# A change to a kernel

A Trainium2 kernel in raw Bass. Each change is traced through the code before it is run; then its result is given, and at the end why.

## The inputs

From the reference program:

~~~python
kernel_name = 'mk_lm_tower_d1_tok_ids1024_r4_e8c4a8'
~~~

The reference program's inputs, by name, type and shape:

~~~text
x: int32 [1, 2048]
L0_tok_weight: float32 [32000, 256]
L0_attn_w_cq: float32 [256, 96]
L0_attn_g_qnorm: float32 [96]
L0_attn_w_dq_nope: float32 [96, 512]
L0_attn_w_dq_rope: float32 [96, 1024]
L0_attn_w_ckv: float32 [256, 32]
L0_attn_g_kvnorm: float32 [32]
L0_attn_w_dk_nope: float32 [32, 512]
L0_attn_w_dv: float32 [32, 512]
L0_attn_w_krope: float32 [256, 64]
L0_attn_w_imp: float32 [256, 1]
L0_attn_w_selk: float32 [256, 1536]
L0_attn_w_selv: float32 [256, 512]
L0_attn_w_wink: float32 [256, 1536]
L0_attn_w_winv: float32 [256, 512]
L0_attn_w_gate: float32 [256, 3]
L0_attn_w_proj: float32 [512, 256]
L0_ffn_router_w: float32 [8, 256]
L0_ffn_w_gate: float32 [8, 512, 256]
L0_ffn_w_up: float32 [8, 512, 256]
L0_ffn_w_down: float32 [8, 256, 512]
~~~

## The kernel

This version passes the check below. Parts that the changes do not touch are left out, as marked.

~~~python
from contextlib import ExitStack
import concourse.bass as bass
from concourse import mybir
F32 = mybir.dt.float32
F32R = mybir.dt.float32r
BF16 = mybir.dt.bfloat16
I32 = mybir.dt.int32
ALU = mybir.AluOpType
ACT = mybir.ActivationFunctionType
AX = mybir.AxisListType
P = 128
T = 2048
# ... lines 13 to 18 left out
DV = 32
# ... lines 20 to 25 left out
NJ = T // CH
WINDOW, SELECT, LATENT = 0, 1, 2
# ... lines 28 to 40 left out
class Count:
    def __init__(self, eng, sem, base=0, after=None):
        self.eng, self.sem, self.base, self.n, self.after = eng, sem, base, 0, after
# ... lines 44 to 46 left out
    def wait(self):
        self.eng.wait_ge(self.sem, self.base + self.n)
        if self.after is not None:
            self.eng.sem_inc(self.after, 1)
class Signal:
# ... lines 52 to 54 left out
    def prime(self, eng):
        eng.sem_inc(self.sem, self.prime_by)
    def wait(self, eng, t, k):
        eng.wait_ge(self.sem, self.per * t + (self.prime_by - self.per * self.t0 + k - self.k0 + 1))
    def after(self, ins):
        return ins.then_inc(self.sem, 1)
def embed(nc, g, a, x, weight):
# ... lines 62 to 67 left out
    with ExitStack() as ctx:
# ... lines 69 to 90 left out
        def _(sp):
# ... lines 92 to 119 left out
            for n, total in enumerate((32, 32, 64)):
                sp.wait_ge(wst[n], total)
        @block.gpsimd
        def _(pool):
# ... lines 124 to 158 left out
            nc.gpsimd.tensor_tensor(g.wsm_lo[:], wsm[:], g.wsm_hi[:].bitcast(F32), ALU.subtract).then_inc(s["whi"], 1)
            pool.wait_ge(s["whi"], 2)
            nc.gpsimd.tensor_tensor(g.wv_lo[:], wvw[:], g.wv_hi[:].bitcast(F32), ALU.subtract).then_inc(s["whi"], 1)
            for n in range(NG):
# ... lines 163 to 165 left out
                kw = wkw[:, :, n, :]
                nc.gpsimd.tensor_copy(wq_s[k][:, 0, :], wq[:, n, :]).then_inc(s["ws"], 1)
                nc.gpsimd.tensor_copy(wkw_s[k][:, 0], kw).then_inc(s["ws"], 1)
                pool.wait_ge(s["ws"], 4 * n + 1)
                nc.gpsimd.tensor_tensor(wq_s[k][:, 1, :], wq[:, n, :], wq_s[k][:, 0, :].bitcast(F32), ALU.subtract).then_inc(s["ws"], 1)
                pool.wait_ge(s["ws"], 4 * n + 2)
                nc.gpsimd.tensor_tensor(wkw_s[k][:, 1], kw, wkw_s[k][:, 0].bitcast(F32), ALU.subtract).then_inc(s["ws"], 1)
# ... lines 173 to 175 left out
        def _(act):
            act.wait_ge(s["const"], 2)
            nc.scalar.activation(early[:], g.ones[:, 0:1], ACT.Sqrt)
            for n in range(NCHUNK):
# ... lines 180 to 184 left out
                if n == NCHUNK - 4:
                    act.wait_ge(s["wd"], 32)
                    for first in (QL, 0, KVL):
                        nc.scalar.copy(g.wd[first:first + KVL], wd[QL:P]).then_inc(s["wdhi"], 1)
# ... lines 189 to 198 left out
        def _(dve):
            for n in range(NCHUNK):
# ... lines 201 to 203 left out
                if n == NCHUNK - 3:
                    dve.wait_ge(s["wdhi"], 3)
                    nc.vector.tensor_tensor(g.wd[2 * KVL:3 * KVL], wd[QL:P], g.wd[QL:P].bitcast(F32), ALU.subtract).then_inc(s["wdlo"], 1)
# ... lines 207 to 217 left out
            def threshold(j):
# ... lines 219 to 223 left out
                for t in range(4 * j, 4 * j + 4):
                    nc.vector.scalar_tensor_tensor(rows[:, t, :], rows[:, t, :], 1.0, below[:, t, :], ALU.mult, ALU.subtract,
# ... lines 226 to 240 left out
def merge(*streams):
    out = [((n + 0.5) / len(s), k, t) for k, s in enumerate(streams) for n, t in enumerate(s)]
    return [t for _, _, t in sorted(out, key=lambda x: x[:2])]
EARLY = 6
def front_tasks():
    kw = [("kw", j, part) for j in range(NJ) for part in (1, 2)]
    kr = [("kr", j, n) for j in range(NJ) for n in range(2)]
    values = lambda b: [("v", b, t) for t in range(NT)]
    first = [("kw", j, 0) for j in range(NJ)]
    ranks = [("rank", c, 0) for c in range(NT)]
    second = merge(kw[:4] + [("lt", j, 0) for j in range(NJ)] + kr + kw[4:], values(WINDOW))
    half = len(second) // 2
    second = second[:half] + merge(second[half:], ranks[:EARLY])
    third = merge(ranks[EARLY:] + [None] * 4, [("q", j, part) for j in range(NJ) for part in range(3)] + [None] * 4,
                  [("kn", m, j) for m in range(NG) for j in range(NJ)] + values(LATENT))
    return first + second + [t for t in third if t]
TASKS = front_tasks()
# ... lines 258 to 264 stand in the diff
    if kind == "kn" or (kind in ("q", "kw") and part == 0):
        return [(t, 0)]
    if kind in ("q", "kw") and part == 2:
        return [(t, 1), (t, 2)]
    return [(t, 0)] if kind == "kr" and part == 1 else []
MADE = [o for t in TASKS for o in products(t)]
MN = {o: n for n, o in enumerate(MADE)}
# ... lines 272 to 279 stand in the diff
    with ExitStack() as ctx:
        tile = lambda n, s, d=F32: ctx.enter_context(nc.sbuf_tensor(n, s, d))
        uT = tile("uT", [P, KC, T], F32R)
        lat_hi, lat_lo = tile("lat_hi", [P, T], F32R), tile("lat_lo", [P, T], F32R)
        stack = tile("lat_stack", [3 * KVL, T], F32R)
        cos, sin, cos_a, sin_a = g.cos, g.sin, tile("cos_a", [P, T]), tile("sin_a", [P, T])
        row = tile("row_all", [P, T])
        sm = tile("sm", [P, NT, NS])
        ss = tile("lat_ss", [P, 2, NT])
        krot = tile("krot", [P, NT, ROPE])
        var, std, inv2 = tile("var_u", [P, NT]), tile("std_u", [P, NT]), tile("inv2", [P, 1])
        less = tile("less", [P, 2, T], BF16)
        turn_r = less[0:NT, 1, 0:4 * P].bitcast(F32).rearrange("p (n q) -> p n q", q=P)
        equal = tile("equal", [P, 2, P], BF16)
        turned = tile("turned0", [P, 4, CH])
        full = tile("full0", [P, NO, CH])
        st_hi, st_lo = tile("st_hi0", [P, NO, CH], F32R), tile("st_lo0", [P, NO, CH], F32R)
        values = g.scratch[:].rearrange("p n (h t d) -> p n h t d", h=H, d=DV)
# ... lines 298 to 304 stand in the diff
            eng.wait_ge(s["x"], TN[t] + 1)
        def turn_done(eng, n):
            if n >= 0:
# ... lines 308 to 315 stand in the diff
        def _(sp):
            def row_trip(n):
                sp.wait_ge(s["turn_c"], n + 1)
                sp.dma_start(g.row_dram[n:n + 1, :].rearrange("o (t p) -> (o t) p", p=P), turn_r[:, n, :]).then_inc(s[f"row{n}"], 16)
                sp.wait_ge(s[f"row{n}"], 16)
                if n:
                    sp.wait_ge(s["ca"], 2)
                    sp.wait_ge(s["x_dve"], READ_NO["kw", NJ - 1, 0])
                sp.dma_start(row[:], g.row_dram[n:n + 1, :].to_broadcast([P, T])).then_inc(s[f"row{n}_in"], 16)
# ... lines 325 to 331 stand in the diff
                    elif kind == "kr":
                        dst = g.kr_dram[h, :, i * CH:(i + 1) * CH]
                    else:
                        dst = (g.q_dram if kind == "q" else g.kw_dram)[h, 0, r, :, i * CH:(i + 1) * CH]
                    sp.dma_start(dst, half[0:rows_of(o), n % NO, :].bitcast(F32)).then_inc(s[f"st{n % NO}"], 16)
            def store_values(b, half):
                sp.wait_ge(s["x_act"], READ_NO["v", b, 8 * half + 7])
                sp.dma_start(g.v_dram[1 if b == WINDOW else 0, :, :, half * 8 * DV:(half + 1) * 8 * DV].rearrange("h p n -> p h n"),
# ... lines 340 to 345 left out
            for j in range(NJ):
                for n, tab in enumerate((cos_a, sin_a)):
                    sp.dma_start(g.tab_dram[j, :, n * CH:(n + 1) * CH], tab[:, j * CH:(j + 1) * CH]).then_inc(s["tst"], 16)
            for n, t in enumerate(TASKS):
                if n >= 2:
                    for o in products(TASKS[n - 2]):
                        store(o)
                if t == ("q", 0, 0):
                    sp.wait_ge(s["llo"], NJ)
                    for j in range(NJ):
                        for i, half in enumerate((lat_hi, lat_lo)):
# ... lines 357 to 360 left out
            for t in TASKS[-2:]:
                for o in products(t):
# ... lines 363 to 366 left out
            for n in range(NO):
                sp.wait_ge(s[f"st{n}"], 32 * len(range(n, len(MADE), NO)))
        @block.gpsimd
        def _(pool):
            pool.wait_ge(s["row0_in"], 16)
            nc.gpsimd.tensor_tensor(sin_a[:], sin[:], row[:], ALU.mult).then_inc(s["ca"], 1)
            nc.gpsimd.tensor_tensor(cos_a[:], cos[:], row[:], ALU.mult).then_inc(s["ca"], 1)
# ... lines 374 to 379 stand in the diff
                return max(lowered, upto)
            made = 0
            behind = [0, 0]
            for t in TASKS:
                lowered = lower(behind.pop(0))
                if t in TURN_NO:
                    pool.wait_ge(s["turn"], TURN_NO[t] + 1)
                    if t[0] == "kr":
                        sums = [(0, 1, ALU.add)]
                    else:
                        sums = [(0, 2, ALU.subtract), (1, 3, ALU.add)]
                    for o, (x, y, op) in zip(products(t), sums):
                        n, r = MN[o], rows_of(o)
                        full_free(pool, n)
                        nc.gpsimd.tensor_tensor(full[0:r, n % NO, :], turned[0:r, x, :], turned[0:r, y, :], op).then_inc(s["full_pool"], 1)
# ... lines 395 to 401 stand in the diff
                kc, j = divmod(n, NJ)
                if n >= 4:
                    pe.wait_ge(s["ut"], n - 3)
                for q in range(4):
                    last = nc.tensor.transpose(bank[n % 4][:, q * P:(q + 1) * P],
                                               g.U[:, 4 * j + q, kc * P:(kc + 1) * P].bitcast(F32), g.ident[:])
                last.then_inc(s["tr"], 1)
# ... lines 409 to 427 left out
            def count_ranks(c):
                pe.wait_ge(s["less"], c + 1)
                for t in range(NT):
                    last = nc.tensor.matmul(bank[7][:, t:t + 1], less[:, c % 2, t * P:(t + 1) * P], g.ones16[:],
# ... lines 432 to 434 left out
                last.then_inc(s["rank"], 1)
            def ring_task(t):
                kind, i, j = t
                n = TN[t]
                b = bank[n % RING]
                if n >= RING:
                    old = TIMES[n - RING]
                    pe.wait_ge(s[READ_BY[old]], READ_NO[old])
                if kind == "kw":
# ... lines 444 to 448 left out
                elif kind == "v" and i == WINDOW:
# ... lines 450 to 453 left out
                elif kind == "kr":
# ... lines 455 to 458 left out
                elif kind == "lt":
                    pe.wait_ge(s["lat"], 1)
                    for q in range(4):
                        last = nc.tensor.transpose(b[:, q * P:(q + 1) * P], sm[:, 4 * i + q, 0:P], g.ident[:])
                elif kind == "v":
                    pe.wait_ge(s["llo"], NJ)
                    last = nc.tensor.matmul(b[:], stack[:, j * P:(j + 1) * P], g.wd[0:3 * KVL, 0, :], start=True, stop=True)
                elif kind == "kn":
                    pe.wait_ge(s["llo"], NJ)
                    last = nc.tensor.matmul(b[:], g.wd[0:3 * KVL, 1, i * P:(i + 1) * P], stack[:, j * CH:(j + 1) * CH], start=True, stop=True)
                else:
                    pe.wait_ge(s["llo"], NJ)
                    cols = slice(j * P, (j + 1) * P)
                    c = slice(i * CH, (i + 1) * CH)
                    for m, (w, l) in enumerate(((0, lat_hi), (0, lat_lo), (1, lat_hi))):
                        last = nc.tensor.matmul(b[:], g.wq0[:, w, cols], l[0:QL, c], start=(m == 0), stop=(m == 2))
                last.then_inc(s["x"], 1)
            for t in TASKS:
                if t[0] != "rank":
                    ring_task(t)
                elif t[1]:
# ... lines 480 to 482 left out
        def _(act):
            act.wait_ge(s["std"], 1)
            nc.scalar.activation(std[:], var[:], ACT.Sqrt).then_inc(s["rt"], 1)
            for n in range(0, 8, 2):
# ... lines 487 to 490 left out
                nc.scalar.copy(uT[:, kc, j * CH:(j + 1) * CH], bank[n % 4][:]).then_inc(s["ut"], 1)
            act.wait_ge(s["rstd"], 1)
            for t in range(NT):
                act.wait_ge(s["sm"], t + 1)
                nc.scalar.activation(sm[:, t, :], bank[4 + t % 2][:, 0:NS], ACT.Copy, scale=g.rstd[:, t:t + 1]).then_inc(s["smev"], 1)
            raised = 0
            def raise_up(upto):
                for n in range(raised, upto):
                    o = MADE[n]
# ... lines 500 to 507 stand in the diff
                kind, i, j = t
                if n == 3:
                    act.wait_ge(s["ls"], 1)
                    nc.scalar.activation(ss[:], ss[:], ACT.Sqrt).then_inc(s["lrt"], 1)
                b = bank[TN[t] % RING] if t in TN else None
                if kind == "v":
                    half = j // 8
                    x_done(act, t)
                    if i == LATENT and j % 8 == 0:
                        act.wait_ge(g.v_stored[half], 16)
                    nc.scalar.activation(values[:, half, :, j % 8, :], b[:].rearrange("p (h d) -> p h d", h=H), ACT.Copy,
                                         scale=g.rstd[:, j:j + 1] if i == WINDOW else 1.0).then_inc(s["x_act"], 1)
                elif kind == "lt":
                    x_done(act, t)
                    c = slice(i * CH, (i + 1) * CH)
# ... lines 523 to 537 stand in the diff
            v = Count(dve, s["v"])
            v.add(nc.vector.tensor_tensor(inv2[:], g.inv[:], g.inv[:], ALU.mult))
            v.add(nc.vector.tensor_tensor(var[:], g.ksum[:], g.ksum[:], ALU.mult))
            v.wait()
            v.add(nc.vector.scalar_tensor_tensor(var[:], var[:], -1.0 / C, g.nonzero[:], ALU.mult, ALU.add))
            v.wait()
            v.add(nc.vector.tensor_scalar(var[:], var[:], inv2[:, 0:1], 1.0 / C, ALU.mult, ALU.mult))
            v.wait()
# ... lines 546 to 571 left out
            def latent_sums():
# ... lines 573 to 580 left out
                dve.sem_inc(s["ls"], 1)
            def latents():
                dve.wait_ge(s["lrt"], 1)
# ... lines 584 to 588 left out
                nc.vector.tensor_tensor(sm[:, :, 0:P], sm[:, :, 0:P], g.gains[:].unsqueeze(1).to_broadcast([P, NT, P]), ALU.mult).then_inc(s["lat"], 1)
            def compare(c):
# ... lines 591 to 594 left out
                if c >= 2:
                    dve.wait_ge(s["rank"], c - 1)
                v.add(nc.vector.tensor_scalar(less[:, k, 0:n + P], row[:, 0:n + P], sc, None, ALU.is_lt))
                if n + P < T:
                    v.add(nc.vector.tensor_scalar(less[:, k, n + P:T], row[:, n + P:T], sc, None, ALU.is_le))
                v.add(nc.vector.scalar_tensor_tensor(equal[:, k, :], row[:, n:n + P], sc, g.strict[:], ALU.is_equal, ALU.mult))
                v.wait()
                dve.sem_inc(s["less"], 1)
            latent_sums()
            for n, t in enumerate(TASKS):
                kind, i, j = t
                c = slice(i * CH, (i + 1) * CH)
                b = bank[TN[t] % RING] if t in TN else None
# ... lines 608 to 610 left out
                if kind == "rank":
                    compare(i)
                elif kind == "kw" and j == 0:
                    o = MN[t, 0]
                    x_done(dve, t)
                    dve.wait_ge(s["row0_in"], 16)
                    full_free(dve, o)
                    nc.vector.tensor_tensor(full[:, o % NO, :], b[:], row[:, c], ALU.mult).then_inc(s["x_dve"], 1)
                    dve.wait_ge(s["x_dve"], READ_NO[t])
                    dve.sem_inc(s["full_dve"], 1)
                elif kind in ("kw", "q") and j:
                    cs, sn = (cos, sin) if kind == "q" else (cos_a, sin_a)
                    x_done(dve, t)
                    if kind == "kw":
                        dve.wait_ge(s["ca"], 2)
                    if j == 1:
                        turn_done(dve, TURN_NO[kind, i, 2] - 1)
                    nc.vector.tensor_tensor(turned[:, 2 * j - 2, :], b[:], (cs, sn)[j - 1][:, c], ALU.mult)
                    nc.vector.tensor_tensor(turned[:, 2 * j - 1, :], b[:], (sn, cs)[j - 1][:, c], ALU.mult).then_inc(s["x_dve"], 1)
                    if j == 2:
                        dve.wait_ge(s["x_dve"], READ_NO[t])
                        dve.sem_inc(s["turn"], 1)
                elif kind == "kr":
                    x_done(dve, t)
                    if j == 0:
                        turn_done(dve, TURN_NO[kind, i, 1] - 1)
                    nc.vector.tensor_tensor(turned[0:ROPE, j, :], b[0:ROPE, :], (cos, sin)[j][0:ROPE, c], ALU.mult).then_inc(s["x_dve"], 1)
# ... lines 638 to 643 stand in the diff
                    nc.vector.tensor_tensor(lat_lo[:, c], b[:], lat_hi[:, c].bitcast(F32), ALU.subtract).then_inc(s["x_dve"], 1)
                    dve.wait_ge(s["lmid"], i + 1)
                    if i == NJ - 1:
                        dve.wait_ge(s["x_dve"], READ_NO[t])
                        dve.sem_inc(s["llo"], NJ)
            dve.wait_ge(s["gt"], 1)
            v.add(nc.vector.tensor_scalar(g.gates[:], bank[6][:, 0:3], 1.0 / T, None, ALU.mult))
            dve.wait_ge(s["rank"], NT)
            v.add(nc.vector.tensor_copy(g.ranks[:], bank[7][:, 0:NT]))
            v.wait()
def select(nc, g, a):
    with ExitStack() as ctx:
# ... lines 656 to 677 left out
        q_hi, q_lo, kw_hi, kw_lo = (g.head0[0:r, n, :] for n, r in enumerate((QA, DQK, QA, DQK)))
        bank = [ctx.enter_context(nc.psum_tensor(f"s_ps{i}", [P, CH], F32)) for i in range(8)]
        s = {k: nc.alloc_semaphore("s_" + k) for k in
             ("w", "t", "p", "v", "rot", "flag", "run", "pos", "hot", "sel", "selc", "selr", "ks", "ks_read", "rope", "kt", "khi", "klo", "vsc", "vone", "st", "ge", "gx", "c1",
              "q", "kw", "low", "m", "m_read", "part", "nm", "turn", "turn_c", "rows", "ones")}
# ... lines 683 to 686 left out
        def _(sp):
            for n, (half, dram, sem) in enumerate(((q_hi, g.q_dram[0], "q"), (kw_hi, g.kw_dram[0], "kw"), (q_lo, g.q_dram[1], "low"), (kw_lo, g.kw_dram[1], "low"))):
# ... lines 689 to 704 left out
            for r, b in enumerate((WINDOW, SELECT)):
# ... lines 706 to 709 left out
            sp.wait_ge(s["low"], 96)
# ... lines 711 to 713 left out
        def _(pool):
# ... lines 715 to 743 left out
            r.add(nc.gpsimd.tensor_tensor(krt[:, :, NOPE:NOPE + HALF], kt1[:], kt2[:], ALU.subtract))
            r.add(nc.gpsimd.tensor_tensor(krt[:, :, NOPE + HALF:DQK], kt3[:], kt4[:], ALU.add))
            r.wait()
            pool.sem_inc(s["rope"], 1)
            pool.wait_ge(s["vone"], 2)
            r.add(nc.gpsimd.tensor_tensor(g.v_one[:, :, 2 * DV:3 * DV], vs[:], g.v_one[:, :, DV:2 * DV].bitcast(F32), ALU.subtract))
            r.wait()
        @block.tensor
        def _(pe):
            done = 0
            def max_products(n, last):
                for t, c in maxima[n:last]:
# ... lines 756 to 758 left out
                    if n == 0:
                        pe.wait_ge(s["q"], 48)
                        pe.wait_ge(s["kw"], 48)
# ... lines 762 to 804 left out
            nc.tensor.transpose(bank[5][0:2 * NT, 0:P], nm[:], g.ident[:]).then_inc(s["turn"], 1)
        @block.scalar
        def _(act):
# ... lines 808 to 819 left out
            nc.scalar.copy(g.v_one[:, :, DV:2 * DV], vs[:]).then_inc(s["vone"], 1)
            act.wait_ge(s["kt"], 1)
            for n in range(2):
                for r in range(0, P, KEEP):
                    nc.scalar.copy(khi[0:DQK, 8 * n:8 * n + 8, r:r + KEEP], bank[n][0:DQK, :].rearrange("p (h k) -> p h k", h=8)).then_inc(s["khi"], 1)
        @block.vector
        def _(dve):
# ... lines 827 to 842 left out
            nc.vector.tensor_tensor(run[:], run[:], flag[:], ALU.subtract).then_inc(s["run"], 1)
# ... lines 844 to 869 left out
            for n in range(2):
                dve.wait_ge(s["khi"], 2 * n + 2)
                for r in range(0, P, KEEP):
                    nc.vector.tensor_tensor(klo[:, 8 * n:8 * n + 8, r:r + KEEP], bank[n][0:DQK, :].rearrange("p (h k) -> p h k", h=8),
                                            khi[0:DQK, 8 * n:8 * n + 8, r:r + KEEP].bitcast(F32), ALU.subtract).then_inc(s["klo"], 1)
# ... lines 875 to 882 left out
            dve.sem_inc(s["nm"], 1)
            dve.wait_ge(s["turn"], 1)
# ... lines 885 to 902 left out
LAST_UNIT = {b: max(i for i, u in enumerate(UNITS) if u[0] == b) for b in ORDER}
def outputs():
    first, last = {}, {}
    for i, (b, j, k) in enumerate(UNITS):
        first.setdefault((b, j), i)
        last[b, j] = i
    done = {o: n for n, o in enumerate(sorted(last, key=last.get))}
    late = sorted(last, key=last.get)[-2:]
    owner = {0: (late[0], -1), 1: (late[1], -1)}
    ends = lambda x: last[x[0]] + NU * x[1]
    bank, before = {}, {}
    for o in sorted(first, key=first.get):
        n = min(owner, key=lambda k: ends(owner[k]))
        assert ends(owner[n]) < first[o]
        bank[o], before[o] = n, owner[n]
# ... lines 918 to 928 left out
def schedule():
    at = {}
    def spread(h, tasks, lo, hi):
        for n, t in enumerate(tasks):
            at.setdefault((h, lo + n * (hi - lo) // len(tasks)), []).append(t)
    for h in range(H):
# ... lines 935 to 937 left out
        else:
            spread(h, prep_tasks("q", 0) + prep_tasks("kw", 0), 6, 24)
        spread(h, prep_tasks("kw", h + 1), HU + 4, HU + 19)
# ... lines 941 to 947 left out
ALL_X = [t for h in range(H) for i in range(NU) for t in AT.get((h, i), ())]
XN = {t: n for n, t in enumerate(ALL_X)}
# ... lines 950 to 952 left out
BN = {b: n for n, b in enumerate(BATCH)}
OUTS = {("out",) + b + (r,): 3 * n + r for n, b in enumerate(BATCH) for r in range(3)}
NO = 3
LAST_MAX = {(t[1], t[2]): XN[t] for t in ALL_X if t[0] == "max"}
WHAT_NO = {b: sum(c[1] == b[1] for c in BATCH[:n + 1]) for b, n in BN.items()}
NEG = {t: n for n, t in enumerate(t for t in ALL_X if t[0] == "neg")}
# ... lines 959 to 976 left out
def attend(nc, g, a):
    with ExitStack() as ctx:
# ... lines 979 to 997 left out
        in_t, full = piece(g.late, 0, 5), piece(g.late, 5, NO)
        st_hi, st_lo = (piece(g.late, 8 + NO * n, NO).bitcast(F32R) for n in range(2))
# ... lines 1000 to 1006 left out
        s = {k: ctx.enter_context(nc.semaphore("h_" + k)) for k in
             ("scores", "p_full", "p_up", "lo_pool", "lo_dve", "cut", "pv", "x", "x_read", "turn", "back", "full", "up", "low_dve", "low_pool", "nmax", "nmax_t",
              "o_read", "s_read", "low0", "low1", "sums", "inv", "inv_st", "weight", "norm", "done", "rec", "whole", "store", "set", "ones", "gset", "k1r",
              "ks", "q", "kw", "kw_low", "v_up", "v_low_w", "v_low_l", "k1", "v_w", "v_l", "rows_w", "rows_l", "in_q", "in_kw", "w_q", "w_kw", "st0", "st1", "st2")}
# ... lines 1011 to 1024 left out
        def lower_done(eng, h, i):
            if i < 0:
                h, i = h - 1, i + NU
            if h >= 0:
                name, n = lower_count(h, i)
                eng.wait_ge(s[name], n)
        def wait_unit(eng, name, h, i):
            if unit(h, i) > 0:
                eng.wait_ge(s[name], unit(h, i))
        def output_of(i):
            return ENDS.get(i)
# ... lines 1036 to 1039 left out
        def low_stored(eng, b, h):
            if b == LATENT or h:
                prev = (SELECT, h) if b == LATENT else (WINDOW if b == WINDOW else LATENT, h - 1)
                low_count(eng, *prev)
                eng.wait_ge(s["o_read"], read_count(prev[0], NJ - 1, prev[1]))
        def low_count(eng, b, h):
            if b == WINDOW:
                eng.wait_ge(s["low0"], 32 * (h + 1))
            else:
                eng.wait_ge(s["low1"], 32 * (2 * h + (1 if b == SELECT else 2)))
# ... lines 1050 to 1053 left out
        def low_done(eng, n):
            own = lambda m: BATCH[m // 3][1] == "q" and m % 3 == 0
            eng.wait_ge(s["low_dve" if own(n) else "low_pool"], sum(own(m) == own(n) for m in range(n + 1)))
        def full_free(eng, n):
            n -= NO
            while n >= 0 and n % 3 == 0 and BATCH[n // 3][1] == "q":
                n -= NO
            if n >= 0:
                low_done(eng, n)
# ... lines 1063 to 1065 left out
        def _(sp):
# ... lines 1067 to 1071 left out
            def load_q(h):
                if h >= 2:
                    wait_unit(sp, "scores", h - 2, NU - 1)
                for n, half in enumerate((q_hi, q_lo)):
# ... lines 1076 to 1078 left out
            def load_kw(h, n):
# ... lines 1080 to 1083 left out
                for part in range(3):
                    sp.dma_start(half[row_start(part):row_start(part) + NOPE, :].bitcast(F32),
                                 g.kw_dram[n, h // 4, part, h % 4 * NOPE:(h % 4 + 1) * NOPE, :]).then_inc(s[("kw", "kw_low")[n]], 16)
            def load_k1(h):
                if h >= 1:
                    wait_unit(sp, "scores", h - 1, LAST_UNIT[LATENT])
                for n, half in enumerate((k1_hi, k1_lo)):
# ... lines 1091 to 1103 left out
            def load_kw_inputs(n):
                j = n % NJ
                if n:
                    sp.wait_ge(s["x_read"], XN["prep", PIN[n - 1][0], "kw", PIN[n - 1][1], 2] + 1)
# ... lines 1108 to 1114 left out
            def load_wkw(gr):
                if gr > 1:
                    sp.wait_ge(s["x"], XN["prep", gr - 1, "kw", NJ - 1, 2] + 1)
                sp.dma_start(wkw[:].rearrange("p s k n -> p (s k n)").bitcast(F32), g.wkw_dram[gr]).then_inc(s["w_kw"], 16)
            def store_out(gr, j, what, part):
                n = OUTS[("out", gr, what, j, part)]
                sp.wait_ge(s["up"], n + 1)
                low_done(sp, n)
                dram = g.q_dram if what == "q" else g.kw_dram
                for i, half in enumerate((st_hi, st_lo)):
                    sp.dma_start(dram[i, gr, part, :, j * CH:(j + 1) * CH], half[:, n % NO, :].bitcast(F32)).then_inc(s[f"st{n % NO}"], 16)
            def outputs_stored(gr):
                last = 24 * gr
                for n in range(NO):
                    sp.wait_ge(s[f"st{n}"], 32 * len(range(n, last, NO)))
            def store_rows(h, n):
                sp.wait_ge(s["nmax_t"], NEG[("neg", h, n)] + 1)
                for r, b in enumerate((LATENT,) if n == 0 else (WINDOW, SELECT)):
                    sp.dma_start(q_hi[h % 2][DQK + b:DQK + b + 1, :].bitcast(F32).rearrange("o (t q) -> o t q", q=P),
                                 nm_t[r * NT:(r + 1) * NT, :].bitcast(F32)).then_inc(s["rows_l" if n == 0 else "rows_w"], 16)
            def store_sums(h, br):
                sp.wait_ge(s["s_read"], read_count(ORDER[br], NJ - 1, h))
                dst = g.sums_dram[h % 2, br].rearrange("(jj two c) -> two jj c", jj=2, c=CH)
                for r in range(2):
                    sp.dma_start(dst[r:r + 1], low_sum[64 * r + DV:64 * r + DV + 1, low_slot(ORDER[br])]).then_inc(s[f"low{low_slot(ORDER[br])}"], 16)
# ... lines 1140 to 1158 left out
            def load_late():
                for what in ("q", "kw"):
# ... lines 1161 to 1170 left out
            for n, half in enumerate((k1_hi, k1_lo)):
# ... lines 1172 to 1176 left out
            for h in range(H):
# ... lines 1178 to 1198 left out
                if prep:
# ... lines 1200 to 1203 left out
                    if not h:
                        store_out(gr, j, "kw", 0)
                        load_kw_inputs(1)
                        store_out(gr, j, "kw", 1)
                        store_out(gr, j, "kw", 2)
# ... lines 1209 to 1225 left out
                if ahead:
                    store_out(*PIN[h + 1], "kw", 0)
                    if h + 2 < len(PIN):
                        load_kw_inputs(h + 2)
                    store_out(*PIN[h + 1], "kw", 1)
# ... lines 1231 to 1253 left out
        def turn_sum(pool, t, r):
            if t[0] == "prep" and t[4] == 2:
                n = out_number(t, 1) + r
                x, y, op = ((0, 2, ALU.subtract), (1, 3, ALU.add))[r]
                if r == 0:
                    pool.wait_ge(s["turn"], batch(t) + 1)
                full_free(pool, n)
                nc.gpsimd.tensor_tensor(full[:, n % NO, :], turned[:, x, :], turned[:, y, :], op).then_inc(s["back"], 1)
        def turn_low(pool, t, part):
            if t[0] == "prep" and t[4] == (2 if part else 0) and (part or t[2] == "kw"):
                n = out_number(t, part)
                pool.wait_ge(s["up"], n + 1)
                nc.gpsimd.tensor_tensor(st_lo[:, n % NO, :], full[:, n % NO, :], st_hi[:, n % NO, :].bitcast(F32), ALU.subtract).then_inc(s["low_pool"], 1)
        def lower(eng, h, i):
            c, low = width(i)
            wait_unit(eng, "p_up", h, i)
            wait_unit(eng, "pv", h, i - LSLOTS)
# ... lines 1271 to 1273 left out
            ns.tensor_tensor(upper if low else p_lo[:, i % LSLOTS, c:CH], prob[low:P, i % NPROB, c:CH],
                             upper.bitcast(F32), ALU.subtract).then_inc(s["lo_dve" if on_dve else "lo_pool"], 1)
# ... lines 1276 to 1278 left out
        def _(pool):
            def split_low(h):
                raw, up = vals[LATENT][:, :, 2 * DV:3 * DV], vals[LATENT][:, :, DV:2 * DV]
                pool.wait_ge(s["v_up"], split_number(h, LATENT))
                nc.gpsimd.tensor_tensor(raw, raw.bitcast(F32), up.bitcast(F32), ALU.subtract).then_inc(s["v_low_l"], 1)
# ... lines 1284 to 1300 left out
        def round_up(act, t, part):
            if t[0] == "prep" and t[4] == (2 if part else 0):
                n = out_number(t, part)
                if n >= NO:
                    act.wait_ge(s[f"st{n % NO}"], 32 * (n // NO))
# ... lines 1306 to 1308 left out
                elif part == 0:
                    act.wait_ge(s["full"], WHAT_NO[t[1:4]])
# ... lines 1311 to 1314 left out
                nc.scalar.copy(st_hi[:, n % NO, :], src).then_inc(s["up"], 1)
        @block.scalar
        def _(act):
            def split_up(h, b):
                act.wait_ge(s["v_w" if b == WINDOW else "v_l"], 16 * (h + 1))
                nc.scalar.copy(vals[b][:, :, DV:2 * DV], vals[b][:, :, 2 * DV:3 * DV].bitcast(F32)).then_inc(s["v_up"], 1)
            def read_sums(h, i):
                out = output_of(i)
                if out:
# ... lines 1324 to 1327 left out
                    nc.scalar.copy(low_sum[64 * (j % 2):64 * (j % 2) + 64, low_slot(b), j // 2, :], ps_o[BANK[out]][2 * DV:P, :]).then_inc(s["s_read"], 1)
            for h in range(H):
                for i in range(NU):
# ... lines 1331 to 1336 left out
                    c, low = width(i)
# ... lines 1338 to 1345 left out
                    nc.scalar.activation(prob[low:P, i % NPROB, c:CH], ps_s[i % 3][low:P, c:CH], ACT.Exp, scale=SCALE).then_inc(s["p_full"], 1)
# ... lines 1347 to 1356 left out
                    if (h, i) == (H - 2, NU - 5):
                        act.wait_ge(g.wp_in, 16)
                        nc.scalar.copy(wp_hi, wp).then_inc(g.wp_up, 1)
# ... lines 1360 to 1430 left out
        def pe_values(pe, h, i):
# ... lines 1432 to 1442 left out
            c, low = width(i)
# ... lines 1444 to 1461 left out
        def dve_task(dve, t):
# ... lines 1463 to 1480 left out
            elif t[0] == "neg":
# ... lines 1482 to 1490 left out
                dve.sem_inc(s["nmax_t"], 1)
            else:
# ... lines 1493 to 1498 left out
                if part == 0:
                    o = out_number(t, 0)
                    if what == "q":
                        dve.wait_ge(s["up"], o + 1)
                        nc.vector.tensor_tensor(st_lo[:, o % NO, :], bank[:], st_hi[:, o % NO, :].bitcast(F32), ALU.subtract).then_inc(s["low_dve"], 1)
                        low_done(dve, o)
                        dve.sem_inc(s["x_read"], 1)
                    else:
                        full_free(dve, o)
                        nc.vector.tensor_tensor(full[:, o % NO, :], bank[:], tab[:, 4, :], ALU.mult).then_inc(s["x_read"], 1)
                        dve.wait_ge(s["x_read"], n + 1)
                        dve.sem_inc(s["full"], 1)
                else:
# ... lines 1512 to 1519 left out
                    else:
# ... lines 1521 to 1523 left out
                        dve.sem_inc(s["turn"], 1)
# ... lines 1525 to 1589 left out
        def _(dve):
            def split_low(h):
                raw, up = vals[WINDOW][:, :, 2 * DV:3 * DV], vals[WINDOW][:, :, DV:2 * DV]
                dve.wait_ge(s["v_up"], split_number(h, WINDOW))
                nc.vector.tensor_tensor(raw, raw.bitcast(F32), up.bitcast(F32), ALU.subtract).then_inc(s["v_low_w"], 1)
# ... lines 1595 to 1602 left out
            for h in range(H):
                for i in range(NU):
# ... lines 1605 to 1638 left out
                    if (h, i) == (H - 2, NU - 3):
                        dve.wait_ge(g.wp_up, 1)
                        nc.vector.tensor_tensor(wp_lo, wp, wp_hi.bitcast(F32), ALU.subtract).then_inc(g.wp_low, 1)
# ... lines 1642 to 1657 left out
def mix(nc, g, a, out):
    with ExitStack() as ctx:
# ... lines 1660 to 1695 left out
        bank = [ctx.enter_context(nc.psum_tensor(f"m_ps{i}", [P, CH], F32)) for i in range(8)]
# ... lines 1697 to 1722 left out
        def _(pool):
# ... lines 1724 to 1746 left out
            for n in range(2):
# ... lines 1748 to 1762 left out
                pool.sem_inc(s["ex"], 1)
# ... lines 1764 to 1781 left out
        def _(pe):
# ... lines 1783 to 1829 left out
            nc.tensor.matmul(bank[2][:, 0:E], g.ones[:], incl[:, :, NT - 1], start=True, stop=True).then_inc(s["rank"], 1)
# ... lines 1831 to 1842 left out
        def _(act):
            def upper_outputs(n):
# ... lines 1845 to 1850 left out
                for k in (slice(0, KB),) if n else (slice(0, 2), slice(2, KB)):
                    nc.scalar.copy(o_hi[:, n % 2, k], o[n % 2][:, k]).then_inc(s["ohi"], 1)
# ... lines 1853 to 1855 left out
            def upper_x(j):
                for kc in range(KC):
                    n = KC * j + kc
                    act.wait_ge(s["xt"], n + 1)
                    nc.scalar.copy(x_hi[:, kc, j * CH:(j + 1) * CH], bank[4 + n % 4][:]).then_inc(s["xhi"], 1)
# ... lines 1861 to 1863 left out
            nc.scalar.copy(rw_hi[:], rw[:]).then_inc(s["whi"], 1)
# ... lines 1865 to 1878 left out
        def _(dve):
# ... lines 1880 to 1885 left out
            def lower_outputs(n):
                if n >= 2:
                    dve.wait_ge(s["y"], 4 * (n - 1))
                for i, k in enumerate((slice(0, KB),) if n else (slice(0, 2), slice(2, KB))):
                    dve.wait_ge(s["ohi"], n + 2 if n else i + 1)
                    nc.vector.tensor_tensor(o_lo[:, n % 2, k], o[n % 2][:, k], o_hi[:, n % 2, k].bitcast(F32), ALU.subtract).then_inc(s["olo"], 1)
# ... lines 1892 to 1905 left out
            def layernorm(j):
# ... lines 1907 to 1910 left out
                for t in range(4 * j, 4 * j + 4):
                    nc.vector.tensor_scalar(x2[:, t, :], h1[:, t, :], mv[:, t, 0:1], rstd[:, t:t + 1], ALU.subtract, ALU.mult).then_inc(s["x2"], 1)
            def lower_x(j):
                c = slice(j * CH, (j + 1) * CH)
                for kc in range(KC):
                    n = KC * j + kc
                    dve.wait_ge(s["xhi"], n + 1)
                    nc.vector.tensor_tensor(x_lo[:, kc, c], bank[4 + n % 4][:], x_hi[:, kc, c].bitcast(F32), ALU.subtract).then_inc(s["xlo"], 1)
# ... lines 1919 to 1921 left out
            nc.vector.tensor_tensor(rw_lo[:], rw[:], rw_hi[:].bitcast(F32), ALU.subtract).then_inc(s["wlo"], 1)
# ... lines 1923 to 1956 left out
                step(nc.vector.tensor_reduce(top["sum"][:], sc["keep%d" % n][:], axis=AX.X, op=ALU.add))
# ... lines 1958 to 1968 left out
            nc.vector.tensor_tensor(excl[:], incl[:], both[:], ALU.subtract).then_inc(s["excl"], 1)
            dve.wait_ge(s["rank"], 1)
# ... lines 1971 to 2015 left out
def experts(nc, g, a, out):
    with ExitStack() as ctx:
# ... lines 2018 to 2114 left out
        def _(act):
            def upper_gate(i, f):
# ... lines 2117 to 2119 left out
                nc.scalar.copy(wt[i % 2][0][:, f, :], raw[i % 2][:, f, :]).then_inc(s["whi"], 1)
            def upper_down(i):
                if i >= 2:
                    act.wait_ge(s["y"], HT * (i - 1))
                nc.scalar.copy(wt[i % 2][0][:, 4:6, :], raw[i % 2][:, 4:6, :]).then_inc(s["whi"], 1)
            def upper_x(i):
# ... lines 2126 to 2128 left out
                nc.scalar.copy(xt[i % 2][0][:].rearrange("p k t -> p (k t)"), ps_t[:]).then_inc(s["xhi"], 1)
            def upper_h(i, f):
# ... lines 2131 to 2134 left out
                nc.scalar.copy(h_hi[:, i % 2, f, :], hm[:, n % 2, :]).then_inc(s["hi"], 1)
# ... lines 2136 to 2167 left out
        def _(dve):
            def lower_gate(i, f):
                dve.wait_ge(s["whi"], gate_split(i, f))
                nc.vector.tensor_tensor(wt[i % 2][1][:, f, :], raw[i % 2][:, f, :], wt[i % 2][0][:, f, :].bitcast(F32), ALU.subtract).then_inc(s["wlo"], 1)
            def lower_down(i):
                dve.wait_ge(s["whi"], down_split(i))
                nc.vector.tensor_tensor(wt[i % 2][1][:, 4:6, :], raw[i % 2][:, 4:6, :], wt[i % 2][0][:, 4:6, :].bitcast(F32), ALU.subtract).then_inc(s["wlo"], 1)
            def lower_x(i):
                dve.wait_ge(s["xhi"], i + 1)
                nc.vector.tensor_tensor(xt[i % 2][1][:].rearrange("p k t -> p (k t)"), ps_t[:],
                                        xt[i % 2][0][:].rearrange("p k t -> p (k t)").bitcast(F32), ALU.subtract).then_inc(s["xlo"], 1)
            def lower_h(i, f):
                n = FB * i + f
                dve.wait_ge(s["hi"], n + 1)
                nc.vector.tensor_tensor(h_lo[:, i % 2, f, :], hm[:, n % 2, :], h_hi[:, i % 2, f, :].bitcast(F32), ALU.subtract).then_inc(s["lo"], 1)
# ... lines 2183 to 2206 left out
def layer(nc, a, out):
# ... lines 2208 to 2218 left out
    with ExitStack() as ctx:
# ... lines 2220 to 2223 left out
        g.before = tile("before", [P, CH], BF16)
        with ExitStack() as mid:
# ... lines 2226 to 2247 left out
            g.late = ctx.enter_context(nc.sbuf_tensor("late", [P, 14 * CH], F32))
# ... lines 2249 to 2254 left out
        g.raw = [ctx.enter_context(nc.sbuf_tensor(f"raw{i}", [P, 6, CH], F32)) for i in range(2)]
# ... lines 2256 to 2274 left out
def head_layout(q_nope, q_rope, k_window):
# ... lines 2276 to 2279 left out
    kw = rows(k_window)
# ... lines 2281 to 2305 left out
~~~

## The check

Each version is built for the chip and then run in the instruction-level simulator with its race detector on. The run must end, and the outputs must be finite and agree with the reference within bounds. A version can fail by a data race, a semaphore race, a deadlock, NaN or inf, wrong values, a read of memory that it has not written, or a refusal by the build. The simulator fills memory that was never written with NaN and refuses most reads of bytes that still belong to an earlier tile.

## Change 1, to the kernel above

~~~diff
--- before.py
+++ after.py
@@ -258,7 +258,7 @@
 TIMES = [t for t in TASKS if t[0] != "rank"]
 TN = {t: n for n, t in enumerate(TIMES)}
 RING = 6
-READ_BY = {t: "x_act" if t[0] in ("v", "kn") or t[:1] + t[2:] == ("q", 0) else "x_dve" for t in TIMES}
+READ_BY = {t: "x_act" if t[0] == "v" else "x_dve" for t in TIMES}
 READ_NO = {t: sum(READ_BY[u] == READ_BY[t] for u in TIMES[:n + 1]) for n, t in enumerate(TIMES)}
 def products(t):
     kind, _, part = t
@@ -272,8 +272,9 @@
 NO = 3
 def maker(o):
     (kind, _, part), r = o
-    return "full_act" if kind == "kn" or (kind == "q" and r == 0) else "full_dve" if kind == "kw" and r == 0 else "full_pool"
+    return "bank" if kind == "kn" or (kind == "q" and r == 0) else "full_dve" if kind == "kw" and r == 0 else "full_pool"
 MAKE_NO = {o: sum(maker(u) == maker(o) for u in MADE[:n + 1]) for n, o in enumerate(MADE)}
+LOW_NO = {o: sum(maker(u) != "bank" for u in MADE[:n + 1]) for n, o in enumerate(MADE)}
 TURNS = [t for t in TASKS if t[0] == "kr" and t[2] == 1 or t[0] in ("q", "kw") and t[2] == 2]
 TURN_NO = {t: n for n, t in enumerate(TURNS)}
 def project(nc, g, a):
@@ -298,7 +299,7 @@
         bank = [ctx.enter_context(nc.psum_tensor(f"b_ps{i}", [P, CH], F32)) for i in range(8)]
         s = {k: nc.alloc_semaphore("b_" + k) for k in
              ("var", "std", "rt", "rstd", "tr", "ut", "turn_r", "turn_c", "row0", "row1", "row0_in", "row1_in", "sm", "smev", "imp", "ca", "rot", "gt",
-              "ls", "lrt", "lat", "lhi", "lmid", "llo", "v", "x", "x_act", "x_dve", "less", "rank", "turn", "full_act", "full_dve", "full_pool",
+              "ls", "lrt", "lat", "lhi", "lmid", "llo", "v", "x", "x_act", "x_dve", "less", "rank", "turn", "full_dve", "full_pool",
               "up", "low", "st0", "st1", "st2", "ust", "tst", "lst", "ranks")}
         block = ctx.enter_context(nc.Block())
         def x_done(eng, t):
@@ -308,8 +309,11 @@
                 last = products(TURNS[n])[-1]
                 eng.wait_ge(s["full_pool"], MAKE_NO[last])
         def full_free(eng, n):
-            if n >= NO:
-                eng.wait_ge(s["low"], n - NO + 1)
+            n -= NO
+            while n >= 0 and maker(MADE[n]) == "bank":
+                n -= NO
+            if n >= 0:
+                eng.wait_ge(s["low"], LOW_NO[MADE[n]])
         def rows_of(o):
             return ROPE if o[0][0] == "kr" else P
         @block.sync
@@ -325,7 +329,10 @@
             def store(o):
                 (kind, i, j), r = o
                 n = MN[o]
-                sp.wait_ge(s["low"], n + 1)
+                if maker(o) == "bank":
+                    sp.wait_ge(s["x_dve"], READ_NO[o[0]])
+                else:
+                    sp.wait_ge(s["low"], LOW_NO[o])
                 for h, half in enumerate((st_hi, st_lo)):
                     if kind == "kn":
                         dst = g.kn_dram[h, i * P:(i + 1) * P, j * CH:(j + 1) * CH]
@@ -374,6 +381,8 @@
             lowered = 0
             def lower(upto):
                 for n in range(lowered, upto):
+                    if maker(MADE[n]) == "bank":
+                        continue
                     r = rows_of(MADE[n])
                     pool.wait_ge(s["up"], n + 1)
                     nc.gpsimd.tensor_tensor(st_lo[0:r, n % NO, :], full[0:r, n % NO, :], st_hi[0:r, n % NO, :].bitcast(F32), ALU.subtract).then_inc(s["low"], 1)
@@ -395,7 +404,7 @@
                 made += len(products(t))
                 behind.append(made)
             lowered = lower(len(MADE))
-            pool.wait_ge(s["low"], len(MADE))
+            pool.wait_ge(s["low"], LOW_NO[MADE[-1]])
         @block.tensor
         def _(pe):
             for n in range(8):
@@ -500,8 +509,12 @@
                     r = rows_of(o)
                     if n >= NO:
                         act.wait_ge(s[f"st{n % NO}"], 32 * (n // NO))
-                    act.wait_ge(s[maker(o)], MAKE_NO[o])
-                    nc.scalar.copy(st_hi[0:r, n % NO, :], full[0:r, n % NO, :]).then_inc(s["up"], 1)
+                    if maker(o) == "bank":
+                        x_done(act, o[0])
+                        nc.scalar.copy(st_hi[:, n % NO, :], bank[TN[o[0]] % RING][:]).then_inc(s["up"], 1)
+                    else:
+                        act.wait_ge(s[maker(o)], MAKE_NO[o])
+                        nc.scalar.copy(st_hi[0:r, n % NO, :], full[0:r, n % NO, :]).then_inc(s["up"], 1)
                 return max(raised, upto)
             made = 0
             for n, t in enumerate(TASKS):
@@ -523,15 +536,12 @@
                     nc.scalar.copy(lat_hi[:, c], b[:]).then_inc(s["lhi"], 1)
                     for first in (0, 2 * KVL):
                         nc.scalar.copy(stack[first:first + KVL, c], b[QL:P, :]).then_inc(s["lhi"], 1)
-                elif READ_BY.get(t) == "x_act":
-                    o = MN[t, 0]
-                    x_done(act, t)
-                    full_free(act, o)
-                    nc.scalar.copy(full[:, o % NO, :], b[:]).then_inc(s["x_act"], 1)
-                    act.wait_ge(s["x_act"], READ_NO[t])
-                    act.sem_inc(s["full_act"], 1)
-                raised = raise_up(made)
-                made += len(products(t))
+                if products(t) and maker(products(t)[0]) == "bank":
+                    made += len(products(t))
+                    raised = raise_up(made)
+                else:
+                    raised = raise_up(made)
+                    made += len(products(t))
             raised = raise_up(len(MADE))
         @block.vector
         def _(dve):
@@ -638,6 +648,10 @@
                     if j == 1:
                         dve.wait_ge(s["x_dve"], READ_NO[t])
                         dve.sem_inc(s["turn"], 1)
+                elif products(t) and maker(products(t)[0]) == "bank":
+                    o = MN[t, 0]
+                    dve.wait_ge(s["up"], o + 1)
+                    nc.vector.tensor_tensor(st_lo[:, o % NO, :], b[:], st_hi[:, o % NO, :].bitcast(F32), ALU.subtract).then_inc(s["x_dve"], 1)
                 elif kind == "lt":
                     dve.wait_ge(s["lhi"], 3 * (i + 1))
                     nc.vector.tensor_tensor(stack[KVL:2 * KVL, c], b[QL:P, :], lat_hi[QL:P, c].bitcast(F32), ALU.subtract).then_inc(s["lmid"], 1)
~~~

### Trace

1. The hunks in order.
- `READ_BY`: only `v` tasks are read by act. `kn` and `("q", j, 0)` move to `x_dve`, so `READ_NO` shifts.
- `maker` gives "bank" for the latter two; `LOW_NO` counts products not from a bank.
- Semaphore `full_act` goes.
- `full_free` skips bank products and waits `low` by `LOW_NO`.
- `store` waits `x_dve` or `low`.
- Pool `lower` skips bank products; the final wait changes.
- Act's `raise_up` copies PSUM to `st_hi`.
- Act's loop drops its write of `full` and raises a bank product at once.
- DVE gets a subtract of PSUM bank and `st_hi` into `st_lo`, incrementing `x_dve`.

2. Numbering. The `kw` tasks give 3 products per j (12) and `kr` gives 4, so 0 to 15 are not from banks. H is 16 and heads go four to a group, so `kn` has 16 tasks. The third merge spaces q by 1/16, `kn` plus `v` by 1/32 and ranks by 1/14. Its start is kn0, q00, rank, kn1, kn2, q01, rank, kn3, kn4, q02, kn5, rank, kn6, q10. Products: kn0=16, q00=17, kn1=18, kn2=19, kn3=20, kn4=21, q02=22 and 23, kn5=24, kn6=25, q10=26, kn7..kn10=27..30, q12=31 and 32, kn11=33, kn12=34, q20=35, kn13..kn15=36..38, q22=39 and 40, q30=41, q32=42 and 43. That is 44, of which 20 come from banks.

3. `low`. Pool increments once per product not skipped, in order. `LOW_NO` of 15 is 16, of 22 is 17, of 43 is 24 = 44-20. The final pool wait is for 24, which is exactly what is issued.

4. `x_dve`. Does each DVE ring task increment once? `kw` 0, `kw`/`q` 1 and 2, `kr` 0 and 1, and `lt` each have one `then_inc`; the new branch has one. `v` is absent from both the count and the increments. `x_act` is now met by `v` alone, matching `READ_NO` in `store_values`. All increments come from one strict FIFO engine.

5. DVE branch selection. `("q", i, 0)` fails `kind in ("kw", "q") and j`; `kn` fails all earlier tests; both reach the new `elif`. `lt` and `v` have empty `products`, so `lt` still reaches its own branch. `kw` part 0 is taken earlier.

6. PSUM reads. Can act and DVE read one bank together? Act does `x_done`, then the copy with `.then_inc(s["up"], 1)`; DVE does `dve.wait_ge(s["up"], o + 1)`. `up` rises once per product in MADE order from act alone, so o+1 means that this copy has completed. PE's write reaches DVE through `x`, act and `up`. Could PE reuse the bank early? It waits `x_dve` at `READ_NO[old]`; that subtract follows act's copy, so both readers are covered.

7. `st_hi` and `st_lo` slots. Product 24 (slot 0): act waits `st0` >= 32*8, both stores of the eight products 0, 3, ..., 21. The store of 21 waits `x_dve`, so DVE has finished reading `st_hi` slot 0 and writing `st_lo`. DVE writes `st_lo` for 24 only after `up` >= 25, behind that same store wait. Where slot owners alternate, as 19 (DVE) then 22 (pool), pool waits `up` >= 23, for which act waited `st1` >= 224, including product 19. The slots are closed by the `st` wait on act.

8. `full` slots. Product 22: 19 and 16 are bank, 13 is not, wait `low` >= 14. Product 31: 28 and 25 skipped, 22 gives 17. Product 39: 36, 33, ..., 18 skipped, 15 gives 16. Product 40: 37 and 34 skipped, 31 found. The skipped products never touch `full`. Each `low` follows `up`, so both readers of the old contents are done. No printed line writes `full` from act any more.

9. Deadlock: DVE now waits for act. Take kn5 at task k, q02 at k-1, kn4 at k-2. DVE waits `up` >= 25. Act must raise 22, 23 and 24.
- 22 and 23 need `full_pool`. Pool needs `turn`, which DVE incremented before kn5, and the long-satisfied `low` of 13 and 14. Its `lower` at k-1 covers products up to k-3, raised by act by k-2.
- 23 needs the store of 20. 24 needs the store of 21: SP stores kn4 at iteration k, waiting only on `x_dve` of kn4, which is behind DVE.
- PE's matmul for kn5 needs a bank freed six ring tasks back.
No wait leads forward.

10. Others of that shape. kn11 (33) needs the store of kn10 (30), two tasks back: same pattern. kn2 (19) needs 16; SP stores kn0 two tasks later, after its `llo` wait, which the earlier `lt` tasks satisfy. The first bank task, kn0, follows `kw` (3, 2) and `v` 15 and needs the store of 13, an older product. q30 (41) needs 38, well back. Could act's `v_stored` wait hold DVE? The first LATENT `v` comes after kn15, and v 8 after q30. Part of SP's loop, lines 357 to 360, is left out; a `store_values` there for WINDOW waits on `v` tasks much earlier in the list.

11. Act's order. For a bank task, `made` grows before `raise_up(made)`, so the product is raised in its own task. Otherwise the one-task lag stays: q02 is raised at kn5, after DVE passed q02. DVE's `turn_done` at q11 needs pool's sums of q02, which depend on nothing later.

12. Store order. A pool product's `low` count implies its own subtract. A bank product's `x_dve` implies the subtract, hence `up`. `store` covers the last two tasks after the loop, and the final `st` totals are unchanged.

13. Operands. The subtract takes one PSUM input and one SBUF input at 128 partitions and writes SBUF; the Trainium skill allows VectorE at most one PSUM tensor input. ScalarE reads PSUM legally. Pool gains no PSUM operand. The removed copy into `full` was exact fp32 without scale, so the high and low values are the same numbers.

14. Weighing. Counts, slots and cross-engine waits all close. The riskiest access is DVE's read of the bank beside act's read, closed by `dve.wait_ge(s["up"], o + 1)`; the riskiest wait is that same line, closed by step 9. The unseen lines of SP's loop are the remaining doubt. The forecast is a pass.

Verdict before the run: it passes the check (chance of passing: 88 in 100).

### Result

The version passed the check. It also gave the right result on a Trainium2 chip.

## Why change 1 passed

A near version deadlocked:

~~~text
DeadlockException: Deadlock detected!
simulate(): machine quiescent with 5 timeline(s) still parked — deadlock:
  Core 0: PL is stuck at I-2151 (UnconditionalBranch, just after kernel.py:388): b_low (Sem163) is 24 and must be >= 44. Everything found on this core that adds to it has run; PL I-760 (TensorTensor, kernel.py:388) is the last in program order.
  Core 0: SP is stuck at I-2162 (EventSemaphore): barrier_Pool_Activation_PE_DVE_SP_release (Sem97) is 0 and must be >= 1. PL I-2165 (EventSemaphore, just before kernel.py:2256) would add 4, but comes 3 instructions after I-2151, where PL is stuck; 6 more instructions would add to it.
[cut]
~~~

From that version to this one:

~~~diff
--- before.py
+++ after.py
@@ -405,5 +405,5 @@
                 behind.append(made)
             lowered = lower(len(MADE))
-            pool.wait_ge(s["low"], len(MADE))
+            pool.wait_ge(s["low"], LOW_NO[MADE[-1]])
         @block.tensor
         def _(pe):
~~~

The riskiest new wait total is the last one on `low`. Pool's `lower` now meets `continue` for every "bank" product, so `low` no longer rises once per entry of `MADE`. `MADE` holds 12 `kw`, 4 `kr`, 12 `q` and 16 `kn` products, 44 in all. The 16 `kn` and four `q` products are "bank", which leaves 24 increments. `pool.wait_ge(s["low"], LOW_NO[MADE[-1]])` asks for exactly 24, since `LOW_NO` of the last entry counts every product in `MADE` that is not "bank".

The near version kept `len(MADE)`. Its message gives the same numbers: `b_low` "is 24 and must be >= 44", with everything that adds to it already run. PL is stuck there, and SP waits for a barrier release that comes after it.

The new DVE read of the bank is the other place. `dve.wait_ge(s["up"], o + 1)` puts it after act's copy, as the Trainium skill's rule on two engines in one PSUM bank and quadrant requires. PE reuses the bank only after `x_dve`, which that subtract increments. `store` and `full_free` use `LOW_NO` or `x_dve` too, so no printed wait on `low` keeps the old count. The deciding rule, that a wait must not exceed the increments issued, comes from code and message.

The trace in hindsight. The forecast was right. Step 3 decided the case the near version breaks: `low` ends at "24 = 44-20", the two numbers in the message. Steps 6 and 9 closed the other real risks, the shared bank read and the new wait of DVE on act. Step 10 left open what SP's omitted lines do with WINDOW values, and step 14 carried that doubt; the pass settles it for the simulator, and the chip run gave the right result.

To carry over. When a change makes some products skip a semaphore's increment, recount every wait on that semaphore, the final drain included, against the increments still issued. Where the skipped work moves to another engine that reads the same PSUM bank, check the wait that orders the two readers and the one that frees the bank.
